# A change to a kernel

A Trainium2 kernel in raw Bass. Each change is traced through the code before it is run; then its result is given, and at the end why.

## The inputs

From the reference program:

~~~python
kernel_name = 'mk_vit_tower_d1_tok_img1024_r4_4b0058'
~~~

The reference program's inputs, by name, type and shape:

~~~text
x: float32 [16, 64, 256, 4]
L0_tok_Wq_w: float32 [64, 64]
L0_tok_Wq_b: float32 [64]
L0_tok_Wk_w: float32 [64, 64]
L0_tok_Wk_b: float32 [64]
L0_tok_Wv_w: float32 [64, 64]
L0_tok_Wv_b: float32 [64]
L0_tok_w_bias: float32 [256, 256]
L0_tok_out_w: float32 [256, 256]
L0_tok_out_b: float32 [256]
L0_tok_ln_g: float32 [256]
L0_tok_ln_b: float32 [256]
L0_tok_local_mask: bool [256, 256]
L0_attn_Wq: float32 [256, 256]
L0_attn_Wk: float32 [256, 256]
L0_attn_Wv: float32 [256, 256]
L0_attn_norm_w: float32 [8, 32]
L0_attn_Wo: float32 [256, 256]
L0_attn_bo: float32 [256]
L0_attn_diff_weight: float32 []
L0_ffn_clip_x: float32 [1]
L0_ffn_clip_down: float32 [1]
L0_ffn_w_gate: float32 [704, 256]
L0_ffn_w_up: float32 [704, 256]
L0_ffn_w_down: float32 [256, 704]
~~~

## The kernel

This version passes the check below. Parts that the changes do not touch are left out, as marked.

~~~python
from contextlib import ExitStack
import concourse.bass as bass
from concourse import mybir
ALU = mybir.AluOpType
ACT = mybir.ActivationFunctionType
AX = mybir.AxisListType
F32 = mybir.dt.float32
BF16 = mybir.dt.bfloat16
U8 = mybir.dt.uint8
I32 = mybir.dt.int32
RMAX = bass.bass_isa.ReduceOp.max
P = 128
NB = 16
L = 256
E = 256
NT = L // P
NK = E // P
NH = 8
DH = E // NH
FH = DH // 2
HG = P // DH
NG = NH // HG
SLOTS = 2 * HG
UNITS = 8
I = 704
NI = (I + P - 1) // P
ROWS = [min(P, I - P * t) for t in range(NI)]
CH = 512
NC = NB * L // CH
TT = CH // P
EPS = 1e-5
EPS_RMS = 1.1920928955078125e-07
QMAX = 127.0
MAGIC = 12582912.0
PAIRS = [[(3, 1, 3), (1, 1, 2), (0, 1, 1)],
         [(0, 2, 3), (1, 2, 2), (5, 1, 1)]]
NPAIR = 6
SROWS = NPAIR * FH
KROWS = SROWS + 2
def slot(g, j):
    return j * NG + g
class Count:
    def __init__(self):
        self.n = 0
        self.k = None
        self.per = 0
    def take(self):
        self.n += 1
        return self.n - 1
    def value(self, n):
        return n if self.k is None else self.k * self.per + n
def at(b, per, off):
    k, c = b
    v = per * c + off
    assert v >= 0, (b, per, off)
    return v if k is None else k * (2 * per) + v
def atp(b, per):
    k, c = b
    v = per * (c // 2 + 1)
    return v if k is None else k * per + v
def back(b, d):
    return (b[0], b[1] - d)
def some(b):
    return b[0] is not None or 0 <= b[1] < NB
def first_of_all(b):
    return b[0] is None and b[1] == 0
def idx(b):
    k, c = b
    return c if k is None else k * 2 + c
FIRST, LAST = 5, 14
TAIL = 4
FILLS = [
    [("max", 2, 11), ("max", 2, 12), ("qkv", 0, 0), ("qkv", 0, 1)],
    [("qkv", 0, 2), ("qkv", 0, 3), ("max", 2, 13), ("max", 2, 14)],
    [("max", 2, 15), ("turn", 2, 1)],
    [],
# ... lines 77 to 81 left out
HEAD = [2, 2, 1, 0, 0, 0, 2, 2]
MIDDLE = [4, 4, 2, 0, 2, 2, 2, 2]
def ring_fills(t, ring):
    return [[(ring.take(), what, back(t, age), j) for what, age, j in fills if some(back(t, age))]
            for fills in FILLS]
def last_of(plan, s, what):
    return [n for n, w, _, _ in plan[s] if w == what][-1]
def schedule(eng, tick, chain=None, links=0):
    ring = Count()
    def peeled(first, end):
        for t in range(first, end):
            tick((None, t), ring_fills((None, t), ring), ring)
    peeled(0, FIRST)
    rounds = (LAST + 1 - FIRST) // 2
    start = ring.n
    for t in range(FIRST, FIRST + 2):
        ring_fills((None, t), ring)
    ring.per = ring.n - start
    ring.n = start
    if chain:
        chain_start, chain.per = chain.n, 2 * links
    with eng.Fori(0, rounds) as k:
        ring.k = k
        if chain:
            chain.k = k
        for t in range(FIRST, FIRST + 2):
            tick((k, t), ring_fills((k, t), ring), ring)
        ring.k = None
        if chain:
            chain.k = None
            assert chain.n == chain_start + chain.per, (chain.n - chain_start, chain.per)
            chain.n = chain_start + rounds * chain.per
    ring.n = start + rounds * ring.per
    peeled(LAST + 1, NB + TAIL)
def build(nc, xt, xn, wa, ba, ob, wbt, maskt, outw, lng, lnb, wq, wk, wv, wo, nw, bo, dwt,
          clipx, clipd, wg, wu, wd, out):
    scr = nc.dram_tensor("split_scratch", [2, 2, P, NPAIR, NG * L], BF16, kind="Internal").ap()
    with ExitStack() as keep:
        def sem(name):
            return keep.enter_context(nc.semaphore(name))
        def kept(name, shape, dt=F32):
            return keep.enter_context(nc.sbuf_tensor(name, shape, dt))
# ... lines 124 to 132 left out
        sdb = kept("sdb", [P, E])
        swd = kept("swd", [P, NK])
        W = {n: sem(n + "_weights_loaded") for n in "mixer bias out_b out_w norm wo qkv".split()}
# ... lines 136 to 138 left out
        S = {n: sem(n) for n in """k_exp q_exp ekv_ready numden_done y_ready yT_done yT_copied out_done
# ... lines 140 to 146 left out
        def stand(eng):
            eng.sem_inc(s_passed, 1)
# ... lines 149 to 151 left out
        with ExitStack() as work:
            def sb(name, shape, dt=F32):
                return work.enter_context(nc.sbuf_tensor(name, shape, dt))
            def ps(name, shape, dt=F32):
                return work.enter_context(nc.psum_tensor(name, shape, dt))
# ... lines 157 to 219 left out
            ex = ps("ex", [P, 2, 512])
# ... lines 221 to 223 left out
            qt = [ex[:, 0].bitcast(BF16), ex[:, 1].bitcast(BF16), osum[:, 0].bitcast(BF16), osum[:, 1].bitcast(BF16)]
            sdp = ex[:, 0]
            s_id = sem("identities_ready")
            s_wq = sem("ffn_weights_quantised")
            s_wt = sem("ffn_weights_turned")
            s_wc = [sem("ffn_turned_copied_even"), sem("ffn_turned_copied_odd")]
            s_inv = sem("ffn_weight_scales_ready")
            s_mg = sem("ffn_weights_rounded")
            s_fv = sem("ffn_weights_vector_chain")
            s_ew = sem("ew_product_ready")
            s_sd = sem("down_scale_diagonal")
            s_sp = sem("down_scale_spread")
            order = (2, 0, 1)
            tiles = [[(t, r) for t, r in enumerate(ROWS)], [(t, r) for t, r in enumerate(ROWS)],
                     [(t, P) for t in range(NK)]]
            turns = []
            for t in range(NI):
                for k in range(NK):
                    turns.append((2, quoted[2][:, k, t * P:t * P + ROWS[t]], P, ROWS[t],
                                  wdt[0:ROWS[t], t, k * P:(k + 1) * P]))
            for n, wt in ((0, wgt), (1, wut)):
                for t in range(NI):
                    for k in range(NK):
                        turns.append((n, quoted[n][0:ROWS[t], t, k * P:(k + 1) * P], ROWS[t], P,
                                      wt[:, k, t * P:t * P + ROWS[t]]))
            with nc.Block() as block:
                @block.sync
                def _(sp):
                    def rows(w):
                        return w.rearrange("(k p) e -> p k e", p=P)
                    def every(v, n):
                        return bass.AP(v.tensor, v.offset, [[0, P], [1, n]])
                    sp.dma_start(xts[:, 0], xt[0].rearrange("(k p) l -> p k l", p=P)).then_inc(s_xt[0], 16)
                    sp.dma_start(was[:], wa).then_inc(W["mixer"], 16)
# ... lines 258 to 277 left out
                    def load_x(b):
                        par = b[1] % 2
                        if some(back(b, 2)):
                            sp.wait_ge(S["k_exp"], at(back(b, 2), 1, 1))
                            sp.wait_ge(S["h0_ready"], at(back(b, 2), 1, 1))
                            stand(sp)
                        sp.dma_start(xts[:, par], xt[bass.ds(idx(b), 1)].rearrange("o (k p) l -> p (o k) l", p=P)
                                     ).then_inc(s_xt[par], 16)
                        sp.dma_start(xns[:, par], xn[bass.ds(idx(b), 1)].rearrange("o (k p) l -> p (o k) l", p=P)
                                     ).then_inc(s_xn[par], 16)
                    def write_parts(b):
                        par = b[1] % 2
                        for side in range(2):
                            for part, ready in enumerate(("qk_high", "qk_middle", "qk_split")):
                                first, step, n = PAIRS[side][part]
                                sp.wait_ge(S[ready], at(b, 2, side + 1))
                                sp.dma_start(scr[par, side, :, first:first + step * (n - 1) + 1:step, :],
                                             spl[:, side, part, :].unsqueeze(1).broadcast_to([P, n, NG * L])
                                             ).then_inc(S["scratch_written"], 16)
                    def load_stacks(b):
                        par = b[1] % 2
                        sp.wait_ge(S["scratch_written"], at(b, 96, 96))
                        stand(sp)
                        if some(back(b, 2)):
                            sp.wait_ge(S["scores_done"], at(back(b, 2), 16, 16))
                        for g in range(NG):
                            for side, dst in ((0, qst), (1, kst)):
                                sp.dma_start(dst[0:SROWS, par, g:NG * SLOTS:NG, :],
                                             scr[par, side, :, :, g * L:(g + 1) * L].rearrange("(j f) n q -> (f n) j q", f=FH)
                                             ).then_inc(s_stack[g][par], 16)
                    def max_row(b, g):
                        par = b[1] % 2
                        for part in range(2):
                            sp.dma_start(qst[SROWS + part:SROWS + part + 1, par, g:NG * SLOTS:NG, :],
                                         mrow[0:SLOTS, g, part, :]).then_inc(s_mrow[g][par], 16)
# ... lines 313 to 327 left out
                def _(pe):
                    def mm(o, a, b, start=True, stop=True):
                        return nc.tensor.matmul(o, a, b, start=start, stop=stop)
                    def turn(o, a):
                        return nc.tensor.transpose(o, a, ident[:])
                    def turn_weights(m):
                        for n in range(m * NI * NK, (m + 1) * NI * NK):
                            _, src, rows, cols, dst = turns[n]
                            if n % (NI * NK) == 0:
                                pe.wait_ge(s_wq, m + 1)
                            if n >= 4:
                                pe.wait_ge(s_wc[n % 2], (n - 4) // 2 + 1)
                            nc.tensor.transpose(qt[n % 4][0:cols, 0:rows], src, identh[0:rows, 0:rows]).then_inc(s_wt, 1)
                    def spread_scales():
                        pe.wait_ge(s_sd, 1)
                        pe.wait_ge(s_wc[0], len(turns) // 2)
                        for k in range(NK):
                            last = nc.tensor.matmul(sdp[:, k * P:(k + 1) * P], onesp, sdt[:, k, :],
                                                    start=True, stop=True)
                        last.then_inc(s_sp, 1)
                    def fill(ring, n, what, b, j):
                        bank = n % 2
                        par = b[1] % 2
                        if what == "turn":
# ... lines 352 to 355 left out
                            last.then_inc(S["ring_filled"], 1)
                            return
                        if n >= 2:
                            pe.wait_ge(S["ring_drained"], ring.value(n - 1))
# ... lines 360 to 368 left out
                        else:
                            h, t = j // 2, j % 2
                            if j == 0:
                                pe.wait_ge(s_xt[par], atp(b, 16))
                                if first_of_all(b):
                                    pe.wait_ge(W["mixer"], 32)
                            last = mm(rg[:, bank, 0:384], xts[:, par, h, t * P:(t + 1) * P], was[:])
                        last.then_inc(S["ring_filled"], 1)
                    def scores(b, u):
                        par = b[1] % 2
                        g, i, kt = u // 4, u // 2 % 2, u % 2
                        if u % 4 == 0:
                            pe.wait_ge(s_mrow[g][par], atp(b, 32))
                        for half in range(2):
                            if b[0] is not None or 16 * b[1] + 2 * u + half - 1 > 0:
                                pe.wait_ge(S["exp_done"], at(b, 16, 2 * u + half - 1))
                            for j in range(2):
                                m = slot(g, (2 * half + j) * 2 + i)
                                last = mm(ex[:, half, j * L:(j + 1) * L],
                                          kst[0:KROWS, par, m, kt * P:(kt + 1) * P],
                                          qst[0:KROWS, par, m, :])
                            last.then_inc(S["scores_done"], 1)
                    def attend(b, u):
                        par = b[1] % 2
                        g, i, kt = u // 4, u // 2 % 2, u % 2
                        pe.wait_ge(S["exp_done"], at(b, 16, 2 * u + 2))
                        if u == 0:
                            pe.wait_ge(S["v_copied"], at(b, 1, 1))
                        if u % 4 == 0 and (b[0] is not None or 2 * b[1] + g > 0):
                            pe.wait_ge(S["combined"], at(b, 2, g))
                        for h in range(HG):
                            c = (g * HG + h) * DH
                            mm(osum[h * DH:(h + 1) * DH, 0, i * L:(i + 1) * L], vs[:, par, kt, c:c + DH],
                               pr[:, u % 2, h, :], kt == 0, kt == 1)
                        for h in range(HG):
                            last = mm(osum[h * DH:(h + 1) * DH, 1, i * L:(i + 1) * L], ones[:],
                                      pr[:, u % 2, h, :], kt == 0, kt == 1)
                        last.then_inc(S["av_done"], 1)
                    def project(bank, acts, weights, s):
                        for t in range(NT):
                            for k in range(NK):
                                last = mm(gen[:, bank, t * E:(t + 1) * E], acts[:, k, t * P:(t + 1) * P],
                                          weights[:, k, :], k == 0, k == NK - 1)
                        last.then_inc(s, 1)
                    def turn_tokens(bank, src, s):
                        for k in range(NK):
                            for t in range(NT):
                                last = turn(gen[:, bank, k * L + t * P:k * L + (t + 1) * P],
                                            src[:, t, k * P:(k + 1) * P])
                        last.then_inc(s, 1)
                    def tick(t, plan, ring):
                        b1, bg, b2, b3, b4 = t, back(t, 1), back(t, 2), back(t, 3), back(t, 4)
                        for s in range(8):
# ... lines 422 to 427 left out
                            if s == 1 and some(bg):
                                pe.wait_ge(S["x1T_copied"], at(bg, 1, 1))
                                if first_of_all(bg):
                                    pe.wait_ge(W["qkv"], 48)
                                for side, w in ((0, wqs), (1, wks)):
# ... lines 433 to 442 left out
                            if s == 2 and some(b1):
                                if some(bg):
                                    pe.wait_ge(S["qk_rest"], at(bg, 2, 2))
                                pe.wait_ge(S["ekv_ready"], at(b1, 1, 1))
                                if first_of_all(b1):
                                    pe.wait_ge(s_ewt, 1)
                                for q in range(NT):
# ... lines 450 to 458 left out
                            if s == 4 and some(b1):
                                pe.wait_ge(S["y_ready"], at(b1, 2, 2))
                                if first_of_all(b1):
                                    pe.wait_ge(s_id, 7)
                                turn_tokens(0, yy, S["yT_done"])
                            if s == 4 and some(b4):
                                pe.wait_ge(S["x2_ready"], at(b4, 1, 1))
                                if not some(b1) and some(bg):
                                    pe.wait_ge(S["qk_rest"], at(bg, 2, 2))
                                turn_tokens(1, x2, S["x2T_done"])
                            if s == 5 and some(b1):
                                pe.wait_ge(S["yT_copied"], at(b1, 1, 1))
                                if first_of_all(b1):
                                    pe.wait_ge(W["out_w"], 16)
                                project(0, yt, ows, S["out_done"])
                                if first_of_all(b1):
                                    for m in range(3):
                                        turn_weights(m)
                                    spread_scales()
                            if s == 5 and some(b3):
                                pe.wait_ge(S["combined"], at(b3, 2, 2))
                                if some(b4):
                                    pe.wait_ge(S["x2T_copied"], at(b4, 1, 1))
                                else:
                                    pe.wait_ge(S["y_ready"], at(b1, 2, 2))
                                for k in range(NK):
                                    for q in range(NT):
                                        last = turn(gen[:, 1, q * E + k * P:q * E + (k + 1) * P],
                                                    ot[:, b3[1] % 2, k, q * P:(q + 1) * P])
                                last.then_inc(S["oT_done"], 1)
                            if not (s == 2 and some(b1)):
                                for f in fl[head:MIDDLE[s]]:
                                    fill(ring, *f)
                            if s == 7 and some(bg):
                                if some(b1):
                                    pe.wait_ge(S["h0_ready"], at(b1, 1, 1))
                                else:
                                    pe.wait_ge(S["qk_rest"], at(bg, 2, 2))
                                project(0, x1t, wvs, S["v_done"])
                            if s == 0:
                                if some(b3):
                                    attend(b3, 7)
                            elif s != 4 and some(b2):
                                attend(b2, s - 1)
                            for f in fl[MIDDLE[s]:]:
                                fill(ring, *f)
                            if s == 0 and some(bg):
                                pe.wait_ge(S["x1_ready"], at(bg, 1, 1))
                                if some(b2):
                                    pe.wait_ge(S["v_copied"], at(b2, 1, 1))
                                turn_tokens(0, x1, S["x1T_done"])
                            if s == 5 and some(b3):
                                pe.wait_ge(S["squared"], at(b3, 2, 2))
                                if first_of_all(b3):
                                    pe.wait_ge(s_wo, 1)
                                project(1, ot[:, b3[1] % 2], wos, S["wo_done"])
                    schedule(pe, tick)
                @block.scalar
                def _(act):
                    def round_weights(m):
                        n = order[m]
                        act.wait_ge(s_id, 7)
                        act.wait_ge(s_inv, m + 1)
                        for t, r in tiles[n]:
                            last = nc.scalar.activation(raw[n][0:r, t, :], raw[n][0:r, t, :], ACT.Identity,
                                                        bias=magicp[0:r, :], scale=winv[0:r, n, t:t + 1])
                        last.then_inc(s_mg, 1)
                    def copies(m):
                        for n in range(m * NI * NK + 1, (m + 1) * NI * NK, 2):
                            _, _, rows, cols, dst = turns[n]
                            act.wait_ge(s_wt, n + 1)
                            nc.scalar.activation(dst, qt[n % 4][0:cols, 0:rows], ACT.Copy).then_inc(s_wc[1], 1)
                    def normalise(which, dst, src, s):
                        for i in range(NT):
                            last = nc.scalar.activation(dst[:, i, :], src[i], ACT.Identity,
                                                        bias=shift[:, which, i:i + 1],
                                                        scale=rst[:, which, i:i + 1])
                        last.then_inc(s, 1)
                    def tick(t, plan, ring):
                        b1, bg, b2, b3, b4 = t, back(t, 1), back(t, 2), back(t, 3), back(t, 4)
                        for s in range(8):
                            if some(b2):
                                for half in range(2):
                                    act.wait_ge(S["scores_done"], at(b2, 16, 2 * s + half + 1))
                                    if half == 0 and (b2[0] is not None or 8 * b2[1] + s - 1 > 0):
                                        act.wait_ge(S["av_done"], at(b2, 8, s - 1))
                                    nc.scalar.activation(pr[:, s % 2, 2 * half:2 * half + 2, :], ex[:, half, :],
# ... lines 546 to 550 left out
                            if s == 1 and some(b1):
                                act.wait_ge(S["ring_drained"], ring.value(last_of(plan, 1, "qkv")) + 1)
                                if first_of_all(b1):
                                    act.wait_ge(s_ew, 1)
                                    nc.scalar.activation(ewt[:], ewt[:], ACT.Exp).then_inc(s_ewt, 1)
# ... lines 556 to 559 left out
                                nc.scalar.activation(eq[:], kvq[:, 2], ACT.Exp, scale=-1.0).then_inc(S["q_exp"], 1)
                                if first_of_all(b1):
                                    round_weights(0)
                                    round_weights(1)
# ... lines 564 to 578 left out
                                    act.wait_ge(S["amax_ready"], at(back(b4, 1), 1, 1))
                                    stand(act)
                                h3 = hall[:, bass.ds(idx(b4), 1)].rearrange("p o t e -> p (o t) e")
                                normalise(2, x2, [h3[:, i, :] for i in range(NT)], S["x2_ready"])
                            if s == 4 and some(b1):
                                act.wait_ge(S["yT_done"], at(b1, 1, 1))
                                if some(bg):
                                    act.wait_ge(S["out_done"], at(bg, 1, 1))
                                nc.scalar.activation(yt[:], gen[:, 0, :], ACT.Copy).then_inc(S["yT_copied"], 1)
                                if first_of_all(b1):
                                    round_weights(2)
                            if s == 4 and some(b4):
                                act.wait_ge(S["x2T_done"], at(b4, 1, 1))
                                nc.scalar.activation(x2t[:, :, bass.ds(idx(b4) * L, L)], gen[:, 1, :], ACT.Copy
                                                     ).then_inc(S["x2T_copied"], 1)
                            if s == 5 and some(b3):
                                act.wait_ge(S["oT_done"], at(b3, 1, 1))
                                if some(back(b3, 1)):
                                    act.wait_ge(S["meansq_read"], at(back(b3, 1), 1, 1))
# ... lines 598 to 601 left out
                            if s == 6 and some(b1):
                                act.wait_ge(S["ln_rstd"], at(b1, 1, 1))
                                normalise(0, hw, [hw[:, i, :] for i in range(NT)], S["xhat_ready"])
                                if first_of_all(b1):
                                    copies(0)
                            if s == 7 and some(bg):
                                act.wait_ge(S["v_done"], at(bg, 1, 1))
                                if some(b3):
                                    act.wait_ge(S["av_done"], at(b3, 8, 8))
                                nc.scalar.activation(vs[:, bg[1] % 2], gen[:, 0, :], ACT.Copy
                                                     ).then_inc(S["v_copied"], 1)
                            if s == 7 and some(b1):
                                act.wait_ge(S["ln2_rstd"], at(b1, 1, 1))
                                if some(bg):
                                    act.wait_ge(S["x1T_done"], at(bg, 1, 1))
                                normalise(1, x1, [h1[:, i, :] for i in range(NT)], S["x1_ready"])
                                if first_of_all(b1):
                                    copies(1)
                                    copies(2)
                    schedule(act, tick)
                @block.vector
                def _(ve):
                    chain = Count()
                    done = [0]
                    def wlink(ins):
                        done[0] += 1
                        ins.then_inc(s_fv, 1)
                        ve.wait_ge(s_fv, done[0])
                    def weight_scales(m):
                        n = order[m]
                        ve.wait_ge(s_wf[n], 16 if n == 2 else 32)
                        for t, r in tiles[n]:
                            last = nc.vector.tensor_reduce(wmax[0:r, n, t:t + 1], raw[n][0:r, t, :], AX.X,
                                                           ALU.max, apply_absolute_value=True)
                        wlink(last)
                        dst = swd[:] if n == 2 else sgu[:, n, :]
                        wlink(nc.vector.tensor_scalar(dst, wmax[:, n, 0:len(tiles[n])], 1.0 / QMAX, None, ALU.mult))
                        nc.vector.reciprocal(winv[:, n, 0:len(tiles[n])], dst).then_inc(s_inv, 1)
                    def clamp_weights(m):
                        n = order[m]
                        ve.wait_ge(s_mg, m + 1)
                        for t, r in tiles[n]:
                            last = nc.vector.tensor_scalar(raw[n][0:r, t, :], raw[n][0:r, t, :],
                                                           MAGIC - QMAX - 1.0, MAGIC + QMAX, ALU.max, ALU.min)
                        wlink(last)
                        for t, r in tiles[n]:
                            last = nc.vector.tensor_scalar(quoted[n][0:r, t, :], raw[n][0:r, t, :],
                                                           MAGIC, None, ALU.subtract)
                        last.then_inc(s_wq, 1)
                    def copy(n):
                        _, _, rows, cols, dst = turns[n]
                        ve.wait_ge(s_wt, n + 1)
                        nc.vector.tensor_copy(dst, qt[n % 4][0:cols, 0:rows]).then_inc(s_wc[0], 1)
                    def copies(m):
                        for n in range(m * NI * NK, (m + 1) * NI * NK, 2):
                            copy(n)
                    def scale_wo():
                        ve.wait_ge(W["wo"], 64)
                        nc.vector.tensor_scalar(dwb[:, 1:2], dwb[:, 0:1], -1.0, None, ALU.mult)
                        wlink(nc.vector.tensor_scalar(dwb[:, 2:3], dwb[:, 0:1], -1.0, 1.0, ALU.mult, ALU.add))
                        for k in range(NK):
                            nc.vector.tensor_scalar(wos[:, k, :], wos[:, k, :], nws[:, k:k + 1], dwb[:, 2:3],
                                                    ALU.mult, ALU.mult)
                        nc.vector.tensor_scalar(bob[:], bob[:], dwb[:, 2:3], None, ALU.mult).then_inc(s_wo, 1)
                    def spread_scales():
                        ve.wait_ge(s_id, 4)
                        for k in range(NK):
                            last = nc.vector.tensor_scalar(sdt[:, k, :], ident[:], swd[:, k:k + 1], None, ALU.mult)
                        last.then_inc(s_sd, 1)
                    def link(ins):
                        n = chain.take()
                        ins.then_inc(S["vector_chain"], 1)
                        ve.wait_ge(S["vector_chain"], chain.value(n) + 1)
                    def stats(which, src, s):
                        for i in range(NT):
                            last = nc.vector.bn_stats(bst[:, which, i, :], src[i])
                        link(last)
                        stand(ve)
                        for i in range(NT):
                            last = nc.vector.bn_aggr(mv[:, which, i, :], bst[:, which, i, :])
                        link(last)
                        nc.vector.tensor_scalar(shift[:, which, :], mv[:, which, :, 0], -1.0, None, ALU.mult)
                        nc.vector.tensor_scalar(var[:, which, :], mv[:, which, :, 1], EPS, None,
                                                ALU.add).then_inc(s, 1)
                    def drain(ring, n, what, b, j):
                        bank = n % 2
                        par = b[1] % 2
                        ve.wait_ge(S["ring_filled"], ring.value(n) + 1)
                        if what == "turn":
                            if some(back(b, 1)):
                                ve.wait_ge(s_mrow[j][(b[1] + 1) % 2], atp(back(b, 1), 32))
                            link(nc.vector.tensor_copy(mrow[0:SLOTS, j, 0, :], rg[0:SLOTS, bank, 0:L]))
                            last = nc.vector.tensor_tensor(mrow[0:SLOTS, j, 1, :], rg[0:SLOTS, bank, 0:L],
                                                           mrow[0:SLOTS, j, 0, :], ALU.subtract)
                        elif what == "max":
                            g, t, pair = j // 8, j // 4 % 2, j % 4
                            c = g * SLOTS + pair * 2
                            last = nc.vector.tensor_reduce(nm[:, par, t, c:c + 2],
                                                           rg[:, bank, :].rearrange("p (s k) -> p s k", s=2),
                                                           AX.X, ALU.max, negate=True)
                        else:
                            h, t = j // 2, j % 2
                            if j == 0 and some(back(b, 1)):
                                ve.wait_ge(S["ekv_ready"], at(back(b, 1), 1, 1))
                                ve.wait_ge(S["q_exp"], at(back(b, 1), 1, 1))
                            last = nc.vector.tensor_tensor(
                                kvq[:, :, t, h * P:(h + 1) * P], rg[:, bank, 0:384].rearrange("p (w c) -> p w c", w=3),
                                bas[:].rearrange("p (w c) -> p w c", w=3), ALU.add)
                        last.then_inc(S["ring_drained"], 1)
                    def combine(b, g):
                        ve.wait_ge(S["av_done"], at(b, 8, 4 * g + 4))
                        link(nc.vector.transpose(st[:], osum[:, 1, :]))
                        link(nc.vector.reciprocal(sr[:], st[:].rearrange("p (n c) -> p n c", c=DH)[:, :, 0]))
                        link(nc.vector.transpose(rr[:], sr[:].unsqueeze(2).broadcast_to([P, 16, DH])))
                        link(nc.vector.tensor_tensor(tt[:], osum[:, 0, :], rr[:], ALU.mult))
                        if some(back(b, 2)):
                            ve.wait_ge(S["wo_done"], at(back(b, 2), 1, 1))
                        nc.vector.scalar_tensor_tensor(ot[:, b[1] % 2, g, :], tt[:, L:2 * L], dwb[:, 1:2], tt[:, 0:L],
                                                       ALU.mult, ALU.add).then_inc(S["combined"], 1)
                    def tick(t, plan, ring):
# ... lines 722 to 724 left out
                        for s in range(8):
# ... lines 726 to 732 left out
                                    ve.wait_ge(S["qk_high"], at(bg, 2, side + 1))
                                    if side == 0 and some(b2):
                                        ve.wait_ge(S["qk_split"], at(b2, 2, 2))
                                    nc.vector.tensor_tensor(rest[:, side, :], gen[:, side, :], spl[:, side, 0, :],
                                                            ALU.subtract).then_inc(S["qk_rest"], 1)
                            if s == 3 and some(b1):
                                if first_of_all(b1):
                                    weight_scales(0)
                                    weight_scales(1)
                                ve.wait_ge(S["q_exp"], at(b1, 1, 1))
                                for q in range(NT):
                                    ve.wait_ge(S["numden_done"], at(b1, 2, q + 1))
                                    link(nc.vector.scalar_tensor_tensor(yw[:, q, :], eq[:, q, :], 1.0,
                                                                        gen[:, q, E:2 * E], ALU.add, ALU.mult))
                                    link(nc.vector.reciprocal(yw[:, q, :], yw[:, q, :]))
                                    if q == 0 and some(bg):
                                        ve.wait_ge(S["yT_done"], at(bg, 1, 1))
                                    nc.vector.tensor_tensor(yy[:, q, :], gen[:, q, 0:E], yw[:, q, :], ALU.mult
                                                            ).then_inc(S["y_ready"], 1)
                            if s == 4 and first_of_all(b1):
                                clamp_weights(0)
                                weight_scales(2)
                                clamp_weights(1)
                                scale_wo()
                            if s == 4 and some(b2):
                                combine(b2, 0)
                            if s == 7 and some(b1):
                                ve.wait_ge(S["h1_ready"], at(b1, 1, 1))
                                stats(1, [h1[:, i, :] for i in range(NT)], S["ln2_stats"])
                                if first_of_all(b1):
                                    copies(1)
                                    copies(2)
                                    ve.wait_ge(s_sp, 1)
                                    nc.vector.tensor_copy(sdb[:], sdp[:, 0:E])
                            for f in plan[s][head:]:
                                drain(ring, *f)
                            if s == 0 and some(b4):
                                ve.wait_ge(S["wo_done"], at(b4, 1, 1))
                                ve.wait_ge(S["rms_ready"], at(b4, 1, 1))
                                ve.wait_ge(S["h1_kept"], at(b4, 1, 1))
                                for i in range(NT):
                                    last = nc.vector.scalar_tensor_tensor(
                                        h3[:, i, :], gen[:, 1, i * E:(i + 1) * E], rms[:, i:i + 1], h3[:, i, :],
# ... lines 776 to 786 left out
                            if s == 5 and some(b1):
                                ve.wait_ge(S["out_done"], at(b1, 1, 1))
                                ve.wait_ge(S["xnb_ready"], at(b1, 1, 1))
                                nc.vector.tensor_tensor(hw[:], gen[:, 0, :].rearrange("p (t e) -> p t e", t=NT),
                                                        xns[:, b1[1] % 2], ALU.add).then_inc(S["h0_ready"], 1)
                                ve.wait_ge(S["h0_ready"], at(b1, 1, 1))
                                stats(0, [hw[:, i, :] for i in range(NT)], S["ln_stats"])
                                if first_of_all(b1):
                                    spread_scales()
                                    clamp_weights(2)
                                    copies(0)
                    nc.vector.memset(ones[:], 1.0)
                    nc.vector.memset(expo[:], -0.5)
                    wlink(nc.vector.memset(wmax, 1.0))
                    ve.wait_ge(W["bias"], 32)
                    nc.vector.tensor_tensor(ewt[:], ewt[:], msk[:].bitcast(U8), ALU.mult).then_inc(s_ew, 1)
                    schedule(ve, tick, chain, 2 * NT + 3 * 2 + NG * 4 + NG)
                @block.gpsimd
                def _(pool):
                    nc.gpsimd.memset(ident[:], 0.0).then_inc(s_id, 1)
# ... lines 807 to 818 left out
                    def power(dst, src, s):
                        nc.gpsimd.tensor_tensor(dst, src, expo[:], ALU.pow).then_inc(s, 1)
                    def every(v):
                        return v.unsqueeze(1).broadcast_to([P, NT, E])
                    def scales(which, b, powered, s):
                        power(rst[:, which, :], var[:, which, :], powered)
                        pool.wait_ge(powered, at(b, 1, 1))
                        nc.gpsimd.tensor_tensor(shift[:, which, :], shift[:, which, :], rst[:, which, :], ALU.mult
                                                ).then_inc(s, 1)
                    def tick(t, plan, ring):
                        b1, bg, b3, b4 = t, back(t, 1), back(t, 3), back(t, 4)
                        if some(b1):
                            par = b1[1] % 2
                            pool.wait_ge(s_xn[par], atp(b1, 16))
                            if first_of_all(b1):
                                pool.wait_ge(W["out_b"], 16)
                            nc.gpsimd.tensor_tensor(xns[:, par], xns[:, par], every(obb[:]), ALU.add
# ... lines 836 to 876 left out
        with ExitStack() as ffn:
            def sb(name, shape, dt=F32):
                return ffn.enter_context(nc.sbuf_tensor(name, shape, dt))
# ... lines 880 to 895 left out
            gup = ffn.enter_context(nc.psum_tensor("gup", [P, 3, 2, 512], F32))
            F = {n: sem("ffn_" + n) for n in """clip_loaded clip_exp constants inverse_ready top_ready top_spread scale_ready
                x_magic xq_clamped xq_ready gate_done up_done silu_done
                ups_ready even_ready odd_ready hid_max chain""".split()}
            def ntile(c, t):
                return c * NI + t
            def of(c, t):
                if t < 0:
                    c, t = c - 1, t + NI
                return c * (NI // 2) + t // 2 + 1
            def made(eng, c, t):
                eng.wait_ge(F["odd_ready" if t % 2 else "even_ready"], of(c, t))
            def chunks(eng, chunk):
                chunk(0, True, False)
                with eng.Fori(1, NC - 1) as c:
                    chunk(c, False, False)
                chunk(NC - 1, False, True)
            with nc.Block() as block:
                @block.sync
                def _(sp):
                    for j, c in enumerate((clipx, clipd)):
                        sp.dma_start(clip[:, j:j + 1], bass.AP(c.tensor, c.offset, [[0, P], [1, 1]])
                                     ).then_inc(F["clip_loaded"], 16)
# ... lines 919 to 924 left out
                    def spread(j):
                        pool.wait_ge(F["top_ready"], j + 1)
                        nc.gpsimd.partition_all_reduce(top[:, j, 1:2], top[:, j, 0:1], P, RMAX
                                                       ).then_inc(F["top_spread"], 1)
                    def chunk(c, first, last):
                        for t in range(1, NI, 2):
                            r = ROWS[t]
                            pool.wait_ge(F["ups_ready"], of(c, t))
                            nc.gpsimd.tensor_tensor(hid[0:r, t, bass.ds(c * CH, CH)], ups[0:r, t // 2, :],
                                                    sil[0:r, t % 3, :], ALU.mult).then_inc(F["odd_ready"], 1)
# ... lines 935 to 944 left out
                    def magic_of(c):
                        v = x2t[:, :, bass.ds(c * CH, CH)]
                        nc.scalar.activation(v, v, ACT.Identity, bias=magic[:], scale=inv[:, 0:1]
                                             ).then_inc(F["x_magic"], 1)
# ... lines 949 to 968 left out
                def _(ve):
                    done = [0]
                    def link(ins):
                        done[0] += 1
                        ins.then_inc(F["chain"], 1)
                        ve.wait_ge(F["chain"], done[0])
                    def scale_of(j):
                        ve.wait_ge(F["top_spread"], j + 1)
                        link(nc.vector.tensor_scalar(scl[:, j:j + 1], top[:, j, 1:2], sig[:, j:j + 1],
                                                     1.0 / QMAX, ALU.mult, ALU.mult))
                        nc.vector.reciprocal(inv[:, j:j + 1], scl[:, j:j + 1]).then_inc(F["inverse_ready"], 1)
# ... lines 980 to 984 left out
                    scale_of(0)
                    nc.vector.tensor_scalar(sga[:], sgu[:], scl[:, 0:1], None, ALU.mult).then_inc(F["scale_ready"], 1)
                    def quantise(c):
                        v = x2t[:, :, bass.ds(c * CH, CH)]
                        ve.wait_ge(F["x_magic"], c + 1)
                        nc.vector.tensor_scalar(v, v, MAGIC - QMAX - 1.0, MAGIC + QMAX, ALU.max, ALU.min
                                                ).then_inc(F["xq_clamped"], 1)
                        ve.wait_ge(F["xq_clamped"], c + 1)
                        nc.vector.tensor_scalar(xq[:, :, bass.ds(c * CH, CH)], v, MAGIC, None, ALU.subtract
                                                ).then_inc(F["xq_ready"], 1)
                    def largest(c, half):
                        t = half * NI // 2
                        made(ve, c, t + NI // 2 - 2)
                        made(ve, c, t + NI // 2 - 1)
                        nc.vector.tensor_reduce(hmx[:, half, bass.ds(c, 1)],
                                                hid[:, t:t + NI // 2, bass.ds(c * CH, CH)], AX.XY, ALU.max,
                                                apply_absolute_value=True).then_inc(F["hid_max"], 1)
                    def chunk(c, first, last):
                        for t in range(0, NI, 2):
                            r = ROWS[t]
                            ve.wait_ge(F["up_done"], ntile(c, t) + 1)
                            ve.wait_ge(F["silu_done"], ntile(c, t) + 1)
                            nc.vector.scalar_tensor_tensor(hid[0:r, t, bass.ds(c * CH, CH)], gup[0:r, t % 3, 1, :],
                                                           sga[0:r, 1, t:t + 1], sil[0:r, t % 3, :],
                                                           ALU.mult, ALU.mult).then_inc(F["even_ready"], 1)
                            if t == 0 and not last:
                                quantise(c + 1)
                            if t > 0 and not first:
                                largest(c - 1, t // 2 - 1)
# ... lines 1014 to 1021 left out
                    scale_of(1)
                    nc.vector.tensor_scalar(sda[:], sdb[:], scl[:, 1:2], None, ALU.mult).then_inc(F["scale_ready"], 1)
                @block.tensor
                def _(pe):
# ... lines 1026 to 1044 left out
            D = {n: sem("down_" + n) for n in """magic first_clamp hq_ready done scaled out_ready""".split()}
# ... lines 1046 to 1048 left out
            dn = ffn.enter_context(nc.psum_tensor("dn", [P, 2, 512], F32))
            dnb = [dn, gup[:, 0]]
            def pairs(eng, chunk):
                for j in range(2):
                    chunk(j, j, True)
                with eng.Fori(1, NC // 2) as k:
                    for j in range(2):
                        chunk(k * 2 + j, j, False)
            with nc.Block() as block:
                @block.scalar
                def _(act):
                    act.wait_ge(F["inverse_ready"], 2)
                    def chunk(c):
                        v = hid[:, :, bass.ds(c * CH, CH)]
                        nc.scalar.activation(v, v, ACT.Identity, bias=magic[:], scale=inv[:, 1:2]
                                             ).then_inc(D["magic"], 1)
                    with act.Fori(0, NC) as c:
                        chunk(c)
                @block.vector
                def _(ve):
                    def quantise(c, par, first):
                        ve.wait_ge(D["magic"], c + 1)
                        if not first:
                            ve.wait_ge(D["done"], c - 1)
                        nc.vector.tensor_scalar(hq[:, par], hid[:, :, bass.ds(c * CH, CH)], MAGIC - QMAX - 1.0, MAGIC,
                                                ALU.max, ALU.subtract).then_inc(D["first_clamp"], 1)
                        ve.wait_ge(D["first_clamp"], c + 1)
                        nc.vector.tensor_scalar(hq[:, par], hq[:, par], QMAX, None, ALU.min).then_inc(D["hq_ready"], 1)
                    def scale(c, par, before):
                        ve.wait_ge(D["done"], c + 1)
                        if before is not None:
                            ve.wait_ge(s_outp[par], before * 16)
                        nc.vector.tensor_tensor(ob[:, par], dnb[par].rearrange("p n (t e) -> p (n t) e", e=E),
                                                sda[:].unsqueeze(1).broadcast_to([P, TT, E]), ALU.mult
                                                ).then_inc(D["scaled"], 1)
# ... lines 1084 to 1098 left out
                    def chunk(c, par, first):
                        pe.wait_ge(D["hq_ready"], c + 1)
                        if not first:
                            pe.wait_ge(D["scaled"], c - 1)
                        for q in range(TT):
                            for t in range(NI):
                                r = ROWS[t]
                                last = nc.tensor.matmul(dnb[par][:, q // 2, (q % 2) * E:(q % 2 + 1) * E],
                                                        hq[0:r, par, t, q * P:(q + 1) * P], wdt[0:r, t, :],
                                                        start=t == 0, stop=t == NI - 1)
                        last.then_inc(D["done"], 1)
                    pairs(pe, chunk)
                @block.gpsimd
                def _(pool):
                    def chunk(c, par, first):
                        pool.wait_ge(D["scaled"], c + 1)
                        nc.gpsimd.tensor_tensor(ob[:, par], ob[:, par], hrows[:, bass.ds(c * TT, TT), :], ALU.add
                                                ).then_inc(D["out_ready"], 1)
                    pairs(pool, chunk)
                @block.sync
                def _(sp):
                    def chunk(c, par, first):
                        sp.wait_ge(D["out_ready"], c + 1)
                        stand(sp)
                        sp.dma_start(orows[:, bass.ds(c * TT, TT), :], ob[:, par]).then_inc(s_outp[par], 16)
                    pairs(sp, chunk)
                    for par in range(2):
                        sp.wait_ge(s_outp[par], NC // 2 * 16)
def kernel(**inputs):
# ... lines 1128 to 1134 left out
    F_ = x.shape[1]
# ... lines 1136 to 1154 left out
    args = [nc.dram_tensor(n, v.shape, mybir.dt.from_np(v.dtype), kind="ExternalInput").ap()
            for n, v in arrays.items()]
    args.append(nc.dram_tensor("out_h", (NB * L, E), F32, kind="ExternalOutput").ap())
# ... lines 1158 to 1161 left out
~~~

## The check

Each version is built for the chip and then run in the instruction-level simulator with its race detector on. The run must end, and the outputs must be finite and agree with the reference within bounds. A version can fail by a data race, a semaphore race, a deadlock, NaN or inf, wrong values, a read of memory that it has not written, or a refusal by the build. The simulator fills memory that was never written with NaN and refuses most reads of bytes that still belong to an earlier tile.

## Change 1, to the kernel above

~~~diff
--- before.py
+++ after.py
@@ -64,6 +64,8 @@
     return b[0] is not None or 0 <= b[1] < NB
 def first_of_all(b):
     return b[0] is None and b[1] == 0
+def second(b):
+    return b[0] is None and b[1] == 1
 def idx(b):
     k, c = b
     return c if k is None else k * 2 + c
@@ -233,6 +235,7 @@
             s_ew = sem("ew_product_ready")
             s_sd = sem("down_scale_diagonal")
             s_sp = sem("down_scale_spread")
+            s_sdb = sem("down_scale_copied")
             order = (2, 0, 1)
             tiles = [[(t, r) for t, r in enumerate(ROWS)], [(t, r) for t, r in enumerate(ROWS)],
                      [(t, P) for t in range(NK)]]
@@ -377,6 +380,10 @@
                     def scores(b, u):
                         par = b[1] % 2
                         g, i, kt = u // 4, u // 2 % 2, u % 2
+                        if u == 0 and first_of_all(b):
+                            pe.wait_ge(s_wc[0], len(turns) // 2)
+                            pe.wait_ge(s_wc[1], len(turns) // 2)
+                            pe.wait_ge(s_sdb, 1)
                         if u % 4 == 0:
                             pe.wait_ge(s_mrow[g][par], atp(b, 32))
                         for half in range(2):
@@ -472,9 +479,8 @@
                                     pe.wait_ge(W["out_w"], 16)
                                 project(0, yt, ows, S["out_done"])
                                 if first_of_all(b1):
-                                    for m in range(3):
-                                        turn_weights(m)
-                                    spread_scales()
+                                    turn_weights(0)
+                                    turn_weights(1)
                             if s == 5 and some(b3):
                                 pe.wait_ge(S["combined"], at(b3, 2, 2))
                                 if some(b4):
@@ -495,6 +501,9 @@
                                 else:
                                     pe.wait_ge(S["qk_rest"], at(bg, 2, 2))
                                 project(0, x1t, wvs, S["v_done"])
+                                if second(b1):
+                                    turn_weights(2)
+                                    spread_scales()
                             if s == 0:
                                 if some(b3):
                                     attend(b3, 7)
@@ -585,7 +594,7 @@
                                 if some(bg):
                                     act.wait_ge(S["out_done"], at(bg, 1, 1))
                                 nc.scalar.activation(yt[:], gen[:, 0, :], ACT.Copy).then_inc(S["yT_copied"], 1)
-                                if first_of_all(b1):
+                                if second(b1):
                                     round_weights(2)
                             if s == 4 and some(b4):
                                 act.wait_ge(S["x2T_done"], at(b4, 1, 1))
@@ -617,6 +626,7 @@
                                 normalise(1, x1, [h1[:, i, :] for i in range(NT)], S["x1_ready"])
                                 if first_of_all(b1):
                                     copies(1)
+                                if second(b1):
                                     copies(2)
                     schedule(act, tick)
                 @block.vector
@@ -739,6 +749,8 @@
                                 if first_of_all(b1):
                                     weight_scales(0)
                                     weight_scales(1)
+                                if second(b1):
+                                    weight_scales(2)
                                 ve.wait_ge(S["q_exp"], at(b1, 1, 1))
                                 for q in range(NT):
                                     ve.wait_ge(S["numden_done"], at(b1, 2, q + 1))
@@ -751,8 +763,6 @@
                                                             ).then_inc(S["y_ready"], 1)
                             if s == 4 and first_of_all(b1):
                                 clamp_weights(0)
-                                weight_scales(2)
-                                clamp_weights(1)
                                 scale_wo()
                             if s == 4 and some(b2):
                                 combine(b2, 0)
@@ -761,9 +771,10 @@
                                 stats(1, [h1[:, i, :] for i in range(NT)], S["ln2_stats"])
                                 if first_of_all(b1):
                                     copies(1)
+                                if second(b1):
                                     copies(2)
                                     ve.wait_ge(s_sp, 1)
-                                    nc.vector.tensor_copy(sdb[:], sdp[:, 0:E])
+                                    nc.vector.tensor_copy(sdb[:], sdp[:, 0:E]).then_inc(s_sdb, 1)
                             for f in plan[s][head:]:
                                 drain(ring, *f)
                             if s == 0 and some(b4):
@@ -793,8 +804,10 @@
                                 stats(0, [hw[:, i, :] for i in range(NT)], S["ln_stats"])
                                 if first_of_all(b1):
                                     spread_scales()
+                                    clamp_weights(1)
+                                    copies(0)
+                                if second(b1):
                                     clamp_weights(2)
-                                    copies(0)
                     nc.vector.memset(ones[:], 1.0)
                     nc.vector.memset(expo[:], -0.5)
                     wlink(nc.vector.memset(wmax, 1.0))
~~~

### Trace

1. Hunks in the diff's order.
 - `second(b)`: true only for `(None, 1)`, the peeled tick t=1 (FIRST is 5).
 - `s_sdb`: one new semaphore.
 - `scores`: at u=0 of batch 0, PE waits on `s_wc[0]`, `s_wc[1]` and `s_sdb`; this touches `ex` and `osum`.
 - PE s=5, t=0: keeps `turn_weights(0)` and `(1)`.
 - PE s=7, t=1: gains `turn_weights(2)` and `spread_scales()`, writing `qt` (banks of `ex` and `osum`) and `sdp`.
 - Scalar: `round_weights(2)` moves to t=1 s=4, `copies(2)` to t=1 s=7.
 - Vector: `weight_scales(2)` moves to t=1 s=3; `clamp_weights(1)` to t=0 s=5 before `copies(0)`; `clamp_weights(2)` to t=1 s=5; `copies(2)` and the `sdb` copy to t=1 s=7, with an increment of `s_sdb`.

2. Constants: NI=6, NK=2, so 12 turns per m and 36 in all; `len(turns) // 2` is 18. `order = (2, 0, 1)`: m=0 is the down weight, m=1 the gate weight, m=2 the up weight. Even turns are copied by Vector (`s_wc[0]`), odd ones by Scalar (`s_wc[1]`), each reaching 18 exactly.

3. Tick 0: can PE stall for ever at s=5? `turn_weights(0)` needs `s_wq` ≥ 1, from `clamp_weights(0)` at Vector s=4, whose `s_mg` ≥ 1 comes from Scalar s=1. PE first issues `project(0, yt, ows, S["out_done"])`, so Vector's s=5 block can run: `h0_ready`, `stats(0)`, `spread_scales`, `clamp_weights(1)`. That clamp needs `s_mg` ≥ 2 from `round_weights(1)` at Scalar s=1, which needs `s_inv` ≥ 2 from Vector s=3. Neither depends on PE's turns. Vector then does the even copies of m=0; Scalar does the odd ones at s=6 after `ln_rstd`.

4. `turn_weights(1)` runs n=12..23. At n=12 the wait is `(12-4)//2+1` = 5, at n=14 it is 6; both are met by m=0's six copies. At n=16 it is 7, which needs `copies(1)` at Vector s=7. Could Vector first meet a drain whose fill PE issues after the turns? The passing version carries the same edge, n=16 held in PE's s=5 until Vector's s=7 of tick 0, and no fill or drain moves. The edge set of tick 0 up to that point is therefore a subset of one already free of cycles, apart from `clamp_weights(1)`, which step 3 closes. The numbering of `s_fv` comes from `done[0]` in Vector emission order, so removed or moved `wlink` calls renumber themselves.

5. Tick 1, preparation of m=2. Vector s=3 `weight_scales(2)` waits `s_wf[1]` ≥ 32, a load already waited for in tick 0 by the old code. Its reciprocal makes `s_inv` 3. Scalar s=4 `round_weights(2)` waits `s_inv` ≥ 3 and follows `yT_done`, which needs `y_ready`, emitted by Vector after the scales: same direction, no cycle. Vector s=5 waits `s_mg` ≥ 3 from that Scalar step. `clamp_weights(2)` then makes `s_wq` 3.

6. Tick 1, PE s=7. `project(0, x1t, wvs, S["v_done"])` comes first, then `pe.wait_ge(s_wq, 3)`, met by Vector s=5. n=24 needs `s_wc[0]` ≥ 11 and n=26 needs 12, met by m=0 and m=1. n=28 needs 13, from `copies(2)` at Vector s=7, and n=29 needs `s_wc[1]` ≥ 13 from Scalar s=7.

7. Do Vector and Scalar reach those copies without later PE work? Scalar waits `v_done`, issued before the turns; `ln2_rstd`, fed by Vector's `stats(1)`; and `x1T_done` of batch 0, issued by PE at t=1 s=0. Vector waits `h1_ready`, then `stats(1)`, then copies. HEAD[7] and MIDDLE[7] are both 2, so PE has no fills between its head fills and the project. Vector's later drains, `plan[s][head:]`, come after the copies just as PE's later fills come after the turns. The head lines on both engines are left out. The printed pairing shows no cycle.

8. `spread_scales` on PE: `s_sd` is 1 since t=0; `s_wc[0]` ≥ 18 covers every read of `qt[0]`, the bank that `sdp` shares, since n%4=0 turns are even. Scalar's odd copies use other banks (`qt[1]`, `qt[3]`), so waiting on `s_wc[0]` alone suffices. Each of the two matmuls has `start=True`; the Trainium skill's PSUM page says that this clears bits of the bank and not data, and the column ranges are disjoint, so the second does not spoil the first.

9. The moved work now lies nearer to attention. `scores(b, 0)` of batch 0 is the first score work, with b2=0 at t=2. Without guards, it could overwrite `ex` while copies read it. The added waits demand all 18 copies from each side and `s_sdb` = 1, which Vector's copy of `sdp` raises at completion. `attend` writes `osum` later on the same PE stream, after those waits, so the `osum` copies are covered too. PE's wait on `s_sdb` at t=2 needs Vector t=1 s=7, which needs nothing from PE later than `s_sp` of t=1 s=7. No cycle follows.

10. PSUM collisions: the Trainium skill's PSUM page says two engines on one bank and quadrant raise an error even at different addresses. Within the turns, reuse of bank n%4 waits for the copy of n-4; neighbours use different banks. In t=1 neither `scores`, `attend` nor `combine` has a batch yet, and the printed lines give `gen` and `rg` to the other work. Thus `ex` and `osum` are free.

11. Consumers of the late results: `sgu[:, 1]`, `wut` and `sdb` are read in the later ffn and down stages, in separate Blocks. `sda` reads `sdb` there. Nothing printed reads them between t=0 and t=1.

12. Do the inputs of the late work survive until t=1? `raw[1]`, `quoted[1]`, `wmax`, `winv`, `sdt`, `onesp` and `identh` must hold. Their allocations are in left-out lines. `memset(wmax, 1.0)` takes no `[:]`, so `wmax` may be a view of something else. If any of these bytes are also written through another buffer in t=0 or t=1, such as the stack buffers that `load_stacks` fills, and nothing orders the two, a race would follow. No printed line shows such sharing, so this stays an open risk rather than a finding.

13. Semaphore races: `s_wt`, `s_wc`, `s_inv`, `s_mg`, `s_wq`, `s_sp` and `s_sdb` each have one incrementing engine and monotone waits. All moved calls lie in peeled ticks, so the loop's `chain.per` assertion sees none of them. Operands keep their earlier legal forms.

14. Weighing: the riskiest new access is the t=2 score matmul into `ex[:, 0]` after Vector's late read of `sdp`; `pe.wait_ge(s_sdb, 1)` closes it, with the two `s_wc` waits closing `qt`. The deadlock chains in both ticks resolve. The remaining doubt is hidden aliasing of weight scratch. The forecast is a pass.

Verdict before the run: it passes the check (chance of passing: 66 in 100).

### Result

The version passed the check.

## Why change 1 passed

A near version failed with a data race:

~~~text
PsumBankConflict: PSUM bank conflict (core 0): PE WRITE(ex) and the earlier Activation READ(ex) both use PSUM bank 1, partitions 0-31, and nothing orders them: the earlier instruction is Activation instruction #52 and engine PE is only synchronized with Activation instructions through #51.
Prior Instruction I-2668 : ACT Activation wait:S[ffn_weights_turned]>=34 out=[dt.bfloat16@wut_set+1216:[[1408, 128], [1, 128]]] in=[dt.bfloat16@ex_set+1024:[[2048, 128], [1, 128]], 0, 1, 0] func=ActivationFunctionType.Copy  update:S[ffn_turned_copied_odd]++1
[cut]
~~~

From that version to this one:

~~~diff
--- before.py
+++ after.py
@@ -236,4 +236,5 @@
             s_sd = sem("down_scale_diagonal")
             s_sp = sem("down_scale_spread")
+            s_sdb = sem("down_scale_copied")
             order = (2, 0, 1)
             tiles = [[(t, r) for t, r in enumerate(ROWS)], [(t, r) for t, r in enumerate(ROWS)],
@@ -380,4 +381,8 @@
                         par = b[1] % 2
                         g, i, kt = u // 4, u // 2 % 2, u % 2
+                        if u == 0 and first_of_all(b):
+                            pe.wait_ge(s_wc[0], len(turns) // 2)
+                            pe.wait_ge(s_wc[1], len(turns) // 2)
+                            pe.wait_ge(s_sdb, 1)
                         if u % 4 == 0:
                             pe.wait_ge(s_mrow[g][par], atp(b, 32))
@@ -770,5 +775,5 @@
                                     copies(2)
                                     ve.wait_ge(s_sp, 1)
-                                    nc.vector.tensor_copy(sdb[:], sdp[:, 0:E])
+                                    nc.vector.tensor_copy(sdb[:], sdp[:, 0:E]).then_inc(s_sdb, 1)
                             for f in plan[s][head:]:
                                 drain(ring, *f)
~~~

The weak place is the first `scores(b, 0)` of batch 0, in tick 2. For `half` 1 the guard `16 * b[1] + 2 * u + half - 1 > 0` evaluates to 0 > 0, so no `exp_done` wait precedes the write to `ex[:, 1]`. That bank is also `qt[1]`, which Activation's odd copies read.

The near version conflicted there. Its Activation instruction waits `ffn_weights_turned` >= 34, so it is the copy of n=33, whose slot is `qt[1]`. The last odd turn, n=35, waits only for `s_wc[1]` >= (35-4)//2+1 = 16, which covers odd copies through n=31. This matches "through #51" with the conflicting read at #52. Nothing later ordered n=33 before PE's write.

`pe.wait_ge(s_wc[1], len(turns) // 2)` demands 18 and so covers n=33, the 17th odd copy, and n=35. The `s_wc[0]` wait repeats one that PE already made in `spread_scales`. Whether the `s_sdb` wait is needed by itself was not run.

In the original kernel `copies(2)` ran in tick 0; PE's tick 1 wait on `yT_copied` followed those copies in Activation's order. The message supplies the rule: two engines on one PSUM bank and quadrant must be ordered. The Trainium skill's PSUM page agrees.

The trace in hindsight. The forecast was right. Step 9 decided it: it saw that the first score work could overwrite `ex` during the late copies, and that 18 copies from each side close this. Step 14 puts the `ex[:, 0]` read of `sdp` first, while the conflict actually shown was on `ex[:, 1]`, which the same step leaves to the two `s_wc` waits. 

Step 7 rested on left-out head lines, and step 12 left scratch aliasing open. The pass settles both for the simulator: the run ended and its race detector found no unordered sharing. It settles neither for the chip.

To carry over. When PSUM-reading copies move to a later tick, check that the bank's next writer waits for the last copies too: a ring that waits four turns back leaves the final ones uncovered, and waits on that engine's earlier instructions do not order them.
